# Flow layer: destination rows picked with one stacked bf16 product per tile and summed on the vector engine, with the add-up stage moved one group later

A Trainium2 kernel in raw Bass, reviewed for correctness before it was run.

## The reference

~~~python
import numpy as np
import jax
import jax.numpy as jnp
def _softmax(x, axis=-1):
    return jax.nn.softmax(x, axis=axis)
def _gelu(x):
    return jax.nn.gelu(x, approximate=True)
def _silu(x):
    return jax.nn.silu(x)
def _sigmoid(x):
    return jax.nn.sigmoid(x)
def _layernorm(x, axis=-1, eps=1e-05):
    m = jnp.mean(x, axis=axis, keepdims=True)
    v = jnp.var(x, axis=axis, keepdims=True)
    return (x - m) / jnp.sqrt(v + eps)
def _scatter_add(tgt, idx, src, axis=0):
    return tgt.at[idx].add(src)
def _segment_sum(src, seg, n):
    return jax.ops.segment_sum(src, seg, n)
kernel_name = 'mk_gnn_preln_d4_gnn_r32_1f10a5'
def setup_inputs(seed: int=0):
    np.random.seed(seed)
    _w = jnp.asarray
    def _rec_inputs():
        import jax
        import jax.numpy as jnp
        _gk = jax.random.key(seed)
        x = -0.0005121 + 1.001 * jax.random.normal(jax.random.fold_in(_gk, 1), (3125, 32), jnp.float32)
        _s = jax.random.randint(jax.random.fold_in(_gk, 2), (25000,), 0, 3125, jnp.int32)
        _d = jax.random.randint(jax.random.fold_in(_gk, 3), (25000,), 0, 3125, jnp.int32)
        _loop = jnp.arange(3125, dtype=jnp.int32)
        src = jnp.concatenate([_s, _d, _loop])
        dst = jnp.concatenate([_d, _s, _loop])
        _o = jnp.argsort(dst, stable=True)
        src = src[_o]
        dst = dst[_o]
        edge_attr_16 = 0.000196303 + 1.00016 * jax.random.normal(jax.random.fold_in(_gk, 12), (53125, 16), jnp.float32)
        edge_type_20 = jax.random.randint(jax.random.fold_in(_gk, 14), (53125,), 0, 20, jnp.int32)
        return (x, src, dst, edge_attr_16, edge_type_20)
    x, src, dst, edge_attr_16, edge_type_20 = _rec_inputs()
    def _L0_gnn_setup():
        import jax, jax.numpy as jnp
        import numpy as np
        N = 3125
        E = 50000
        R = 20
        B = 8
        F_IN = 32
        H = 32
        F_OUT = 32
        def _rel_layer(x, src, dst, etypes, V, a, w_loop, bias, activation=None):
            W = jnp.einsum('rb,bio->rio', a, V)
            seg = dst.astype(jnp.int32) * R + etypes.astype(jnp.int32)
            agg = jax.ops.segment_sum(x[src], seg, num_segments=N * R)
            agg = agg.reshape(N, R, -1)
            h = jnp.einsum('nri,rio->no', agg, W) + x @ w_loop + bias
            if activation is not None:
                h = activation(h)
            return h
        key = jax.random.key(seed)
        ks = jax.random.split(key, 10)
        s = 1.0 / np.sqrt(F_IN)
        return {'x': jax.random.normal(ks[0], (N, F_IN), dtype=jnp.float32), 'src': jax.random.randint(ks[1], (E,), 0, N, dtype=jnp.int32), 'dst': jax.random.randint(ks[2], (E,), 0, N, dtype=jnp.int32), 'etypes': jax.random.randint(ks[3], (E,), 0, R, dtype=jnp.int32), 'V1': jax.random.normal(ks[4], (B, F_IN, H), dtype=jnp.float32) * s, 'a1': jax.random.normal(ks[5], (R, B), dtype=jnp.float32) * s, 'loop1': jax.random.normal(ks[6], (F_IN, H), dtype=jnp.float32) * s, 'b1': jnp.zeros((H,), dtype=jnp.float32), 'V2': jax.random.normal(ks[7], (B, H, F_OUT), dtype=jnp.float32) * s, 'a2': jax.random.normal(ks[8], (R, B), dtype=jnp.float32) * s, 'loop2': jax.random.normal(ks[9], (H, F_OUT), dtype=jnp.float32) * s, 'b2': jnp.zeros((F_OUT,), dtype=jnp.float32)}
    _L0_gnn_all = _L0_gnn_setup()
    _L0_gnn_in = {k: v for k, v in _L0_gnn_all.items() if k in ('V1', 'a1', 'loop1', 'b1', 'V2', 'a2', 'loop2', 'b2')}
    del _L0_gnn_all
    def _L1_gnn_setup():
        import jax, jax.numpy as jnp
        import numpy as np
        N_NODES = 50000
        N_EDGES = 50000
        D_FEAT = 32
        key = jax.random.key(seed)
        kx, ke = jax.random.split(key)
        x = jax.random.normal(kx, (N_NODES, D_FEAT), dtype=jnp.float32)
        edge_index = jax.random.randint(ke, (2, N_EDGES), 0, N_NODES, dtype=jnp.int64)
        return {'x': x, 'edge_index': edge_index, 'num_nodes': N_NODES}
    _L1_gnn_all = _L1_gnn_setup()
    _L1_gnn_in = {k: v for k, v in _L1_gnn_all.items() if k in ()}
    del _L1_gnn_all
    def _L2_gnn_setup():
        import jax, jax.numpy as jnp
        import numpy as np
        N_NODES = 50000
        N_EDGES = 50000
        D_NODE = 32
        D_EDGE = 16
        H = 64
        F_OUT = 32
        N_OUT = 32
        def _mlp_params(key, d_in, d_h, d_out):
            k1, k2 = jax.random.split(key)
            s1 = 1.0 / np.sqrt(d_in)
            s2 = 1.0 / np.sqrt(d_h)
            return (jax.random.uniform(k1, (d_in, d_h), jnp.float32, -s1, s1), jnp.zeros((d_h,), jnp.float32), jax.random.uniform(k2, (d_h, d_out), jnp.float32, -s2, s2), jnp.zeros((d_out,), jnp.float32))
        def _mlp(h, W1, b1, W2, b2):
            return jax.nn.relu(jax.nn.relu(h @ W1 + b1) @ W2 + b2)
        key = jax.random.key(seed)
        kx, ke, ka, kf, kb, kn = jax.random.split(key, 6)
        x = jax.random.normal(kx, (N_NODES, D_NODE), jnp.float32)
        edge_index = jax.random.randint(ke, (2, N_EDGES), 0, N_NODES, jnp.int64)
        edge_attr = jax.random.normal(ka, (N_EDGES, D_EDGE), jnp.float32)
        d_flow_in = 2 * D_NODE + D_EDGE
        W1f, b1f, W2f, b2f = _mlp_params(kf, d_flow_in, H, F_OUT)
        W1b, b1b, W2b, b2b = _mlp_params(kb, d_flow_in, H, F_OUT)
        W1n, b1n, W2n, b2n = _mlp_params(kn, 2 * F_OUT, H, N_OUT)
        return dict(x=x, edge_index=edge_index, edge_attr=edge_attr, W1f=W1f, b1f=b1f, W2f=W2f, b2f=b2f, W1b=W1b, b1b=b1b, W2b=W2b, b2b=b2b, W1n=W1n, b1n=b1n, W2n=W2n, b2n=b2n)
    _L2_gnn_all = _L2_gnn_setup()
    _L2_gnn_in = {k: v for k, v in _L2_gnn_all.items() if k in ('W1f', 'b1f', 'W2f', 'b2f', 'W1b', 'b1b', 'W2b', 'b2b', 'W1n', 'b1n', 'W2n', 'b2n')}
    del _L2_gnn_all
    def _L3_gnn_setup():
        import jax, jax.numpy as jnp
        import numpy as np
        N_NODES = 3125
        N_EDGES = 100000
        D_IN = 32
        N_HEADS = 4
        D_HEAD = 8
        key = jax.random.key(seed)
        k1, k2, k3, k4, k5, k6, k7 = jax.random.split(key, 7)
        scale = 1.0 / np.sqrt(D_IN)
        x = jax.random.normal(k1, (N_NODES, D_IN), dtype=jnp.float32)
        Wq = jax.random.normal(k2, (D_IN, N_HEADS * D_HEAD), dtype=jnp.float32) * scale
        Wk = jax.random.normal(k3, (D_IN, N_HEADS * D_HEAD), dtype=jnp.float32) * scale
        Wv = jax.random.normal(k4, (D_IN, N_HEADS * D_HEAD), dtype=jnp.float32) * scale
        Wo = jax.random.normal(k5, (N_HEADS * D_HEAD, D_IN), dtype=jnp.float32) * scale
        src = jax.random.randint(k6, (N_EDGES,), 0, N_NODES)
        dst = jax.random.randint(k7, (N_EDGES,), 0, N_NODES)
        edge_index = jnp.stack([src, dst], axis=0).astype(jnp.int64)
        return {'x': x, 'Wq': Wq, 'Wk': Wk, 'Wv': Wv, 'Wo': Wo, 'edge_index': edge_index}
    _L3_gnn_all = _L3_gnn_setup()
    _L3_gnn_in = {k: v for k, v in _L3_gnn_all.items() if k in ('Wq', 'Wk', 'Wv', 'Wo')}
    del _L3_gnn_all
    return {'x': x, 'src': src, 'dst': dst, 'edge_attr_16': edge_attr_16, 'edge_type_20': edge_type_20, 'L0_gnn_V1': _L0_gnn_in['V1'], 'L0_gnn_a1': _L0_gnn_in['a1'], 'L0_gnn_loop1': _L0_gnn_in['loop1'], 'L0_gnn_b1': _L0_gnn_in['b1'], 'L0_gnn_V2': _L0_gnn_in['V2'], 'L0_gnn_a2': _L0_gnn_in['a2'], 'L0_gnn_loop2': _L0_gnn_in['loop2'], 'L0_gnn_b2': _L0_gnn_in['b2'], 'L2_gnn_W1f': _L2_gnn_in['W1f'], 'L2_gnn_b1f': _L2_gnn_in['b1f'], 'L2_gnn_W2f': _L2_gnn_in['W2f'], 'L2_gnn_b2f': _L2_gnn_in['b2f'], 'L2_gnn_W1b': _L2_gnn_in['W1b'], 'L2_gnn_b1b': _L2_gnn_in['b1b'], 'L2_gnn_W2b': _L2_gnn_in['W2b'], 'L2_gnn_b2b': _L2_gnn_in['b2b'], 'L2_gnn_W1n': _L2_gnn_in['W1n'], 'L2_gnn_b1n': _L2_gnn_in['b1n'], 'L2_gnn_W2n': _L2_gnn_in['W2n'], 'L2_gnn_b2n': _L2_gnn_in['b2n'], 'L3_gnn_Wq': _L3_gnn_in['Wq'], 'L3_gnn_Wk': _L3_gnn_in['Wk'], 'L3_gnn_Wv': _L3_gnn_in['Wv'], 'L3_gnn_Wo': _L3_gnn_in['Wo']}
def reference(x, src, dst, edge_attr_16, edge_type_20, L0_gnn_V1, L0_gnn_a1, L0_gnn_loop1, L0_gnn_b1, L0_gnn_V2, L0_gnn_a2, L0_gnn_loop2, L0_gnn_b2, L2_gnn_W1f, L2_gnn_b1f, L2_gnn_W2f, L2_gnn_b2f, L2_gnn_W1b, L2_gnn_b1b, L2_gnn_W2b, L2_gnn_b2b, L2_gnn_W1n, L2_gnn_b1n, L2_gnn_W2n, L2_gnn_b2n, L3_gnn_Wq, L3_gnn_Wk, L3_gnn_Wv, L3_gnn_Wo):
    import jax
    import jax.numpy as jnp
    def _L0_gnn_ref(x, src, dst, etypes, V1, a1, loop1, b1, V2, a2, loop2, b2):
        import jax, jax.numpy as jnp
        import numpy as np
        N = 3125
        E = 50000
        R = 20
        B = 8
        F_IN = 32
        H = 32
        F_OUT = 32
        def _rel_layer(x, src, dst, etypes, V, a, w_loop, bias, activation=None):
            W = jnp.einsum('rb,bio->rio', a, V)
            seg = dst.astype(jnp.int32) * R + etypes.astype(jnp.int32)
            agg = jax.ops.segment_sum(x[src], seg, num_segments=N * R)
            agg = agg.reshape(N, R, -1)
            h = jnp.einsum('nri,rio->no', agg, W) + x @ w_loop + bias
            if activation is not None:
                h = activation(h)
            return h
        h = _rel_layer(x, src, dst, etypes, V1, a1, loop1, b1, activation=jax.nn.relu)
        h = _rel_layer(h, src, dst, etypes, V2, a2, loop2, b2, activation=None)
        return h
    def _L1_gnn_ref(x, edge_index, num_nodes):
        import jax, jax.numpy as jnp
        import numpy as np
        N_NODES = 50000
        N_EDGES = 50000
        D_FEAT = 32
        src = edge_index[0]
        dst = edge_index[1]
        msgs = x[src]
        out = jax.ops.segment_sum(msgs, dst, num_segments=num_nodes)
        return out
    def _L2_gnn_ref(x, edge_index, edge_attr, W1f, b1f, W2f, b2f, W1b, b1b, W2b, b2b, W1n, b1n, W2n, b2n):
        import jax, jax.numpy as jnp
        import numpy as np
        N_NODES = 50000
        N_EDGES = 50000
        D_NODE = 32
        D_EDGE = 16
        H = 64
        F_OUT = 32
        N_OUT = 32
        def _mlp_params(key, d_in, d_h, d_out):
            k1, k2 = jax.random.split(key)
            s1 = 1.0 / np.sqrt(d_in)
            s2 = 1.0 / np.sqrt(d_h)
            return (jax.random.uniform(k1, (d_in, d_h), jnp.float32, -s1, s1), jnp.zeros((d_h,), jnp.float32), jax.random.uniform(k2, (d_h, d_out), jnp.float32, -s2, s2), jnp.zeros((d_out,), jnp.float32))
        def _mlp(h, W1, b1, W2, b2):
            return jax.nn.relu(jax.nn.relu(h @ W1 + b1) @ W2 + b2)
        past, future = (edge_index[0], edge_index[1])
        x_past = x[past]
        x_future = x[future]
        fwd_in = jnp.concatenate([x_future, x_past, edge_attr], axis=1)
        flow_fwd = _mlp(fwd_in, W1f, b1f, W2f, b2f)
        fwd_agg = jax.ops.segment_sum(flow_fwd, future, num_segments=x.shape[0])
        bwd_in = jnp.concatenate([x_past, x_future, edge_attr], axis=1)
        flow_bwd = _mlp(bwd_in, W1b, b1b, W2b, b2b)
        bwd_agg = jax.ops.segment_sum(flow_bwd, past, num_segments=x.shape[0])
        flow_total = jnp.concatenate([fwd_agg, bwd_agg], axis=1)
        return _mlp(flow_total, W1n, b1n, W2n, b2n)
    def _L3_gnn_ref(x, Wq, Wk, Wv, Wo, edge_index):
        import jax, jax.numpy as jnp
        import numpy as np
        N_NODES = 3125
        N_EDGES = 100000
        D_IN = 32
        N_HEADS = 4
        D_HEAD = 8
        N = x.shape[0]
        src, dst = (edge_index[0], edge_index[1])
        q = (x @ Wq).reshape(N, N_HEADS, D_HEAD)
        k = (x @ Wk).reshape(N, N_HEADS, D_HEAD)
        v = (x @ Wv).reshape(N, N_HEADS, D_HEAD)
        inv_sqrt_d = jnp.asarray(1.0 / np.sqrt(D_HEAD), dtype=x.dtype)
        scores = jnp.einsum('ehd,ehd->eh', q[dst], k[src]) * inv_sqrt_d
        m = jax.ops.segment_max(scores, dst, num_segments=N)
        m = jnp.where(jnp.isfinite(m), m, jnp.zeros_like(m))
        e = jnp.exp(scores - m[dst])
        denom = jax.ops.segment_sum(e, dst, num_segments=N)
        msg = jax.ops.segment_sum(e[:, :, None] * v[src], dst, num_segments=N)
        attn_out = msg / jnp.maximum(denom, 1e-16)[:, :, None]
        out = attn_out.reshape(N, N_HEADS * D_HEAD) @ Wo
        return x + out
    edge_index = jnp.stack([src, dst])
    h = jnp.maximum(_layernorm(x, axis=-1), 0.0)
    x = x + _L0_gnn_ref(h, src, dst, edge_type_20, L0_gnn_V1, L0_gnn_a1, L0_gnn_loop1, L0_gnn_b1, L0_gnn_V2, L0_gnn_a2, L0_gnn_loop2, L0_gnn_b2)
    h = jnp.maximum(_layernorm(x, axis=-1), 0.0)
    x = x + _L1_gnn_ref(h, edge_index, 3125)
    h = jnp.maximum(_layernorm(x, axis=-1), 0.0)
    x = x + _L2_gnn_ref(h, edge_index, edge_attr_16, L2_gnn_W1f, L2_gnn_b1f, L2_gnn_W2f, L2_gnn_b2f, L2_gnn_W1b, L2_gnn_b1b, L2_gnn_W2b, L2_gnn_b2b, L2_gnn_W1n, L2_gnn_b1n, L2_gnn_W2n, L2_gnn_b2n)
    h = jnp.maximum(_layernorm(x, axis=-1), 0.0)
    x = x + _L3_gnn_ref(h, L3_gnn_Wq, L3_gnn_Wk, L3_gnn_Wv, L3_gnn_Wo, edge_index)
    return x
_drawn_inputs = setup_inputs
def setup_inputs(seed=0):
    import zlib
    import numpy as np
    out = dict(_drawn_inputs(seed))
    spreads = {'L0_gnn_b1': (0.0, 0.383),
     'L0_gnn_b2': (0.0, 0.636),
     'L2_gnn_b1f': (0.0, 0.8),
     'L2_gnn_b2f': (0.0, 2.0),
     'L2_gnn_b1b': (0.0, 0.8),
     'L2_gnn_b2b': (0.0, 0.744),
     'L2_gnn_b1n': (0.0, 2.0),
     'L2_gnn_b2n': (0.0, 2.0)}
    factors = {'edge_attr_16': 8.0,
     'L2_gnn_W1f': 4.17,
     'L2_gnn_W2f': 4.681,
     'L2_gnn_W1b': 5.384,
     'L2_gnn_W2b': 3.431,
     'L3_gnn_Wq': 59.58,
     'L3_gnn_Wk': 59.673}
    for name, (base, spread) in spreads.items():
        noise = np.random.default_rng([zlib.crc32(name.encode()), seed]).standard_normal(out[name].shape)
        drawn = base * np.exp(spread * noise) if base else spread * noise
        out[name] = jnp.asarray(drawn.astype(out[name].dtype))
    for name, factor in factors.items():
        out[name] = (out[name] * factor).astype(out[name].dtype)
    return out
~~~

## The kernel before

This version passed the check below.

Parts that the change does not touch are left out, as marked.

~~~python
from contextlib import ExitStack
import concourse.bass as bass
from concourse import mybir
ALU = mybir.AluOpType
ACT = mybir.ActivationFunctionType
F32 = mybir.dt.float32
BF16 = mybir.dt.bfloat16
F16 = mybir.dt.float16
I32 = mybir.dt.int32
U32 = mybir.dt.uint32
AX_X = mybir.AxisListType.X
P = 128
N = 3125
E = 53125
R = 20
NBASIS = 8
F = 32
FE = 16
HID = 64
HEADS, DH = 4, 8
LN_EPS = 1e-5
NB = (N + P - 1) // P
NP_ = NB * P
LAST = N - (NB - 1) * P
EP = P
EC = (E + P - 1) // P
FULL = EC - 1
REST = E - P * FULL
G = 8
BUFS = 5
T = ((E - NB) // P + NB + BUFS * G - 1) // (BUFS * G) * (BUFS * G)
ROUNDS = T // G // BUFS
ONE, DSTL, SRC, TYPE, REC = FE, FE + 1, FE + 2, FE + 3, FE + 4
SB = 4
QJ = (NB // 4) * P + LAST
NEG = -1.0e30
OW = F + HEADS
BANK = 512
class Steps:
    def __init__(self, eng, sem, base=0):
        self.eng, self.sem, self.base, self.count = eng, sem, base, 0
    def done(self, instruction):
        instruction.then_inc(self.sem, 1)
        self.count += 1
        self.eng.wait_ge(self.sem, self.base + self.count)
def pipeline(eng, rounds, step, lag):
    for i in range(rounds):
        for k in range(BUFS):
            step(i, k)
    for k in range(lag):
        step(rounds, k)
def stages(rounds):
    def stage(function, i, k, behind, *more):
        i, k = i + (k - behind) // BUFS, (k - behind) % BUFS
        if not isinstance(i, int) or 0 <= i < rounds:
            function(i, i * BUFS + k, k, *more)
    return stage
def load_aligned(eng, unused, regs, table, first):
    before = first % 4
    eng.load(unused[0:before] + regs, table[:, first - before:first + len(regs)])
def top(x):
    v = x.bitcast(BF16)
    dims = " ".join(f"d{i}" for i in range(1, len(x.shape) - 1))
    v = v.rearrange(f"p {dims} (x two) -> p {dims} x two", two=2)
    return v[(slice(None),) * (len(x.shape)) + (1,)]
def split_parts(dve, v, x):
    v.done(dve.tensor_tensor(x[:, 1], x[:, 0], top(x[:, 0]), ALU.subtract))
    return dve.tensor_tensor(x[:, 2], x[:, 1], top(x[:, 1]), ALU.subtract)
def build(nc, a, out):
    ctx = ExitStack()
    def sb(stack, name, shape, dt=F32):
        return stack.enter_context(nc.sbuf_tensor(name, shape, dt))
    def ps(stack, name, shape, dt=F32):
        return stack.enter_context(nc.psum_tensor(name, shape, dt))
    taken = []
    def sem(stack, name):
        taken.append(stack.enter_context(nc.semaphore(name)))
# ... lines 78 to 89 left out
    with ctx:
        d = {
            "sorted": nc.dram_tensor("sorted_edges", ((T + 1) * P, REC), F32, kind="Internal").ap(),
            "messages": nc.dram_tensor("message_table", (NP_ * R, F), F32, kind="Internal").ap(),
            "nodes": nc.dram_tensor("node_table", (NP_, F), F32, kind="Internal").ap(),
            "type_rows": nc.dram_tensor("type_rows", (T, P), F16, kind="Internal").ap(),
            "src_rows": nc.dram_tensor("source_rows", (T, P), F16, kind="Internal").ap(),
            "kv": nc.dram_tensor("kv_table", (NP_, 2 * F), F32, kind="Internal").ap(),
# ... lines 98 to 122 left out
        s["moved"] = {name: [ctx.enter_context(nc.semaphore(f"{name}_moved{b}")) for b in range(max(BUFS, RBUFS))]
# ... lines 124 to 143 left out
def sort_edges(nc, a, s, d, sb, ps, sem, second):
    with ExitStack() as st:
# ... lines 146 to 153 left out
        with ExitStack() as st2:
# ... lines 155 to 183 left out
            with nc.Block() as block:
# ... lines 185 to 231 left out
                def _(act):
                    act.wait_ge(staged, 96)
                    act.copy(stage[:, :, SRC], src[:]).then_inc(records_staged, 1)
                    act.copy(stage[:, :, TYPE], typ[:]).then_inc(records_staged, 1)
                @block.vector
                def _(dve):
# ... lines 238 to 266 left out
                    v.done(dve.scalar_tensor_tensor(out=off[:], in0=off[:], scalar=float(P),
                                                    in1=pcnt[0:EP, NB:2 * NB], op0=ALU.mult, op1=ALU.add))
                    dve.tensor_tensor(off[:], off[:], run[:, 0:NB], ALU.subtract).then_inc(cols, 1)
                    dve.wait_ge(cols, 1)
                    v.done(dve.tensor_scalar(off[:], off[:], -1.0, None, ALU.add))
                    dve.wait_ge(cols, 2)
                    v.done(dve.tensor_copy(uptoc[:], pcol[0:NB, 0:1]))
                    dve.wait_ge(consts, 11)
# ... lines 275 to 301 left out
                def _(pe):
# ... lines 303 to 305 left out
                    pe.matmul(pcnt[:, NB:2 * NB], below[0:EP, :], cnt[:], start=False, stop=True,
                              skip_group_check=True).then_inc(counts_ready, 1)
                    pe.wait_ge(cols, 1)
                    pe.matmul(pcol[0:NB, 0:1], upto[0:1, :], s["ones"][0:1, 0:1], start=True, stop=True)\
                        .then_inc(cols, 1)
                    pe.wait_ge(tmap, 1)
                    pe.matmul(pdb[0:1, 0:T], s["ones"][0:NB, 0:1], past, start=True, stop=True)\
# ... lines 313 to 367 left out
PARTS = 4
PT_ = T // PARTS
# ... lines 370 to 409 left out
def transpose_nodes(pe, s, pt, h_ready, turned, taken):
    pe.wait_ge(h_ready, 1)
    for c in range((NB + 3) // 4):
# ... lines 413 to 417 left out
        last.then_inc(turned, 1)
def copy_transposed(eng, copy, s, pt, turned, taken):
    for c in range((NB + 3) // 4):
        n = min(4 * P, NP_ - 4 * P * c)
        eng.wait_ge(turned, c + 1)
        copy(s["hT"][0:F, 4 * P * c:4 * P * c + n], pt[c % 2][0:F, 0:n]).then_inc(taken, 1)
TURNS = (NB + 3) // 4
def relation_weights(a, s, sb, sem, st, layer):
    V = sb(st, f"basis{layer}", [F, NBASIS, F])
    coef = sb(st, f"coef{layer}", [F, R * NBASIS])
    W = sb(st, f"w_rel{layer}", [F, R, F])
    Wt = s["w_term"]
    w_in, wstep, w_ready = (sem(st, f"{n}{layer}") for n in ("w_in", "wsteps", "w_ready"))
    def load(sp):
        sp.dma_start(V[:], a[f"L0_gnn_V{layer}"].rearrange("b i o -> i b o")).then_inc(w_in, 16)
        sp.dma_start(coef[:], a[f"L0_gnn_a{layer}"].rearrange("(z r) b -> z (r b)", z=1)
# ... lines 434 to 447 left out
def table_stage(nc, a, s, d, sb, ps, sem, st, layer, W, w_ready):
# ... lines 449 to 483 left out
    def act_part(act, beside=lambda b: None):
        if layer == 1:
            norm_scalar(act, s, ln_var, ln_std)
        for b in range(NB):
            act.wait_ge(made, b + 1)
            if b >= 2:
                act.wait_ge(out[b % 2], 16 * (b // 2))
            act.copy(y[b % 2][:, half:2 * half], py[b % 2][1][:, 0:half]).then_inc(got[1], 1)
            beside(b)
    def pe_part(pe):
# ... lines 494 to 506 left out
RG, RPT, RBUFS = 11, 3, 6
RGT = RG - RPT
RGROUPS = T // RG
assert RGROUPS * RG == T
RW = RPT * P
MIDDLE = NP_ // 2
CHUNKS = (T + P - 1) // P
FIFTHS = 5
# ... lines 515 to 545 left out
def add_up_pass(nc, a, s, d, sb, ps, sem, k, init, finish):
    name = f"rel{k}"
    with ExitStack() as st:
        acc = ps(st, f"{name}_acc", [P, 2 * BANK])
        parts = init(st, acc)
        with ExitStack() as st1:
# ... lines 552 to 561 left out
            V = sb(st1, f"{name}_basis_parts", [3 * F, 3, F * NBASIS])
# ... lines 563 to 579 left out
            with nc.Block() as block:
# ... lines 581 to 692 left out
                def _(act):
                    for g in range(RGROUPS):
                        act.wait_ge(pick_done, g + 1)
                        if g >= 2:
                            act.wait_ge(z_done, g - 1)
                        act.copy(gT[g % 2][:], pp[g % 2][0:3 * F, 0:RW]).then_inc(pick_taken, 1)
                        act.wait_ge(coef_done, g + 1)
                        if g >= 2:
# ... lines 701 to 822 left out
def sum_layer(nc, a, s, d, sb, ps, sem, more):
# ... lines 824 to 826 left out
    GT = G - PT
    with ExitStack() as st:
# ... lines 829 to 833 left out
        with ExitStack() as st2:
# ... lines 835 to 850 left out
            with nc.Block() as block:
# ... lines 852 to 909 left out
                def _(act):
                    for g in range(rounds * bufs):
                        act.wait_ge(pick_done, g + 1)
                        if g >= 2:
                            act.wait_ge(turn_done, g - 1)
                        act.copy(turned[g % 2][:], pp[g % 2][0:3 * F, 0:PT * P]).then_inc(pick_taken, 1)
                        act.wait_ge(turn_done, g + 1)
                        if g >= 2:
                            act.wait_ge(used, g - 1)
                        act.copy(picked[g % 2][:], pt[:, 0:PT * 3 * F]).then_inc(turn_taken, 1)
                @block.tensor
                def _(pe):
                    pe.wait_ge(zeroed, 2)
                    clear_acc(pe, s, zeros, [acc[:, 0:BANK], acc[:, BANK:2 * BANK]])
                    regs = [[pe.alloc_register(f"sum_col{i}{t}") for t in range(G)] for i in range(3)]
                    unused = [pe.alloc_register(f"sum_unused{i}") for i in range(3)]
                    def add(g, t, hot, rhs):
                        col = pe.snap(regs[g % 3][t], min_val=0, max_val=(NB - 1) * F)
                        for x in rhs:
                            last = pe.matmul(acc[:, bass.ds(col, F)], hot, x, start=False, stop=True,
                                             skip_group_check=True)
                        return last
                    def pick(g):
                        load_aligned(pe, unused, regs[g % 3], s["dcol"][0:1, 0, :], g * G)
                        pe.wait_ge(which_ready, g + 1)
                        if g >= 2:
                            pe.wait_ge(pick_taken, g - 1)
                        for c in range(NB):
                            last = pe.matmul(pp[g % 2][0:3 * F, 0:PT * P], hs[:, c].rearrange("p k f -> p (k f)"),
                                             which[g % 2][:, c, :], start=(c == 0), stop=(c == NB - 1))
                        last.then_inc(pick_done, 1)
# ... lines 941 to 955 left out
                    def picked_rows(g):
# ... lines 957 to 961 left out
                        last.then_inc(used, 1)
                    groups = rounds * bufs
                    pick(0)
                    for g in range(groups):
# ... lines 966 to 976 left out
XW = 2 * F + FE + 1
# ... lines 978 to 1027 left out
        v.done(dve.tensor_scalar(si2[:], si2[:], 3, None, ALU.bitwise_and))
        v.done(dve.tensor_copy(sf[:], si2[:]))
        for q in range(4):
            dve.scalar_tensor_tensor(out=f["qm"][:, :, q], in0=sf[:], scalar=float(q), in1=s["rec"][:, :, ONE],
                                     op0=ALU.is_equal, op1=ALU.mult)
    def pool_part(pool):
        pool.iota(f["iotaj"][:], pattern=[[1, QJ]], base=0, channel_multiplier=0,
                  allow_small_or_imprecise_dtypes=True).then_inc(const, 1)
    return f, {"sp": sp_part, "dve": dve_part, "pool": pool_part}
def flow_layer(nc, a, s, d, sb, ps, sem, front):
    G = 4
    rounds = T // G // BUFS
    stage = stages(rounds)
    with ExitStack() as st:
        W1, W2, b2, Wn1, bn1, Wn2, total, zeros, iotaj, srcj, qm = (
            front[n] for n in ("W1", "W2", "b2", "Wn1", "bn1", "Wn2", "total", "zeros", "iotaj", "srcj", "qm"))
        back = sb(st, "backward_sums", [P, QJ])
        accF = ps(st, "flow_acc_fwd", [P, 2 * BANK])
        accB = ps(st, "flow_acc_bwd", [P, 2 * BANK])
        with ExitStack() as st2:
            ibuf = [sb(st2, f"flow_index{b}", [P, G], U32) for b in range(BUFS)]
            hot = [sb(st2, f"flow_onehot{b}", [P, G, P], BF16) for b in range(BUFS)]
            X = [sb(st2, f"flow_x{b}", [P, G, XW]) for b in range(BUFS)]
            OT = sb(st2, "flow_onehot_turned", [P, G, P], BF16)
            hpart = sb(st2, "flow_h_parts", [P, 3, NB * F])
            XT = sb(st2, "flow_x_turned", [XW, G * P])
            H = sb(st2, "flow_hidden", [2 * HID, G * P])
            M = [sb(st2, f"flow_messages{b}", [P, 3, G, 2 * F]) for b in range(BUFS)]
            S = [sb(st2, f"flow_by_q{b}", [P, G, 3, 4 * F], BF16) for b in range(BUFS)]
            J = [sb(st2, f"flow_onehot_j{b}", [P, G, QJ], BF16) for b in range(BUFS)]
            pOT = ps(st2, "p_onehot_turned", [P, 2 * BANK], BF16)
            pXT = ps(st2, "p_x_turned", [P, BANK])
            pH = ps(st2, "p_hidden", [P, BANK])
            pQ = ps(st2, "p_dst_rows", [P, BANK])
            (h_parts, vs, indexed, hot_ready, used, go, ot_done, ot_copied, q_done, q_copied, ea_copied, xt_done,
             xt_copied, h_done, hid_ready, m_done, ms, msg_ready, m_taken) = (
                sem(st2, f"flow_{n}") for n in
                ("h_parts", "steps", "indexed", "hot_ready", "used", "waits", "ot_done", "ot_copied", "q_done",
                 "q_copied", "ea_copied", "xt_done", "xt_copied", "h_done", "hid_ready", "m_done", "mstep",
                 "msg_ready", "m_taken"))
            gathered = s["moved"]["flow"]
            with nc.Block() as block:
                @block.gpsimd
                def _(pool):
                    with pool.Fori(0, rounds) as i:
                        for b in range(BUFS):
                            pool.wait_ge(indexed, i * BUFS + b + 1)
                            pool.sem_inc(go, 1)
                            for t in range(G):
                                pool.indirect_dma_start(
                                    out=X[b][:, t, 0:F], out_offset=None, in_=d["nodes"],
                                    in_offset=bass.IndirectOffsetOnAxis(ap=ibuf[b][:, t:t + 1], axis=0))\
                                    .then_inc(gathered[b], 16)
                @block.vector
                def _(dve):
                    v = Steps(dve, vs)
                    v.done(dve.tensor_copy(hpart[:, 0], s["h"][:]))
                    split_parts(dve, v, hpart[:]).then_inc(h_parts, 1)
                    MS = 3
                    def indices_and_onehots(i, g, b):
                        dve.wait_ge(used, g + 1)
                        dve.tensor_copy(ibuf[b][:], s["idx_src"][:, bass.ds(g * G, G)]).then_inc(indexed, 1)
                        for t in range(G):
                            last = dve.tensor_scalar(hot[b][:, t, :], s["iotab"][:],
                                                     s["dstl"][:, bass.ds(g * G + t, 1)], None, ALU.is_equal)
                        last.then_inc(hot_ready, 1)
                    def source_onehot(g, b, t):
                        dve.tensor_scalar(J[b][:, t, :], iotaj[:], srcj[:, bass.ds(g * G + t, 1)], None, ALU.is_equal)
                    def messages(i, g, b):
                        dve.wait_ge(m_done, g + 1)
                        dve.tensor_tensor(M[b][:, 0], pH[:, 0:2 * G * F].rearrange("p (t f) -> p t f", f=2 * F),
                                          b2[:].unsqueeze(1).to_broadcast([P, G, 2 * F]), ALU.add).then_inc(m_taken, 1)
                        source_onehot(g, b, 0)
                        dve.wait_ge(m_taken, g + 2)
                        dve.tensor_scalar(M[b][:, 0], M[b][:, 0], 0.0, None, ALU.max).then_inc(ms, 1)
                        source_onehot(g, b, 1)
                        dve.wait_ge(ms, g * MS + 1)
                        dve.tensor_tensor(M[b][:, 1], M[b][:, 0], top(M[b][:, 0]), ALU.subtract).then_inc(ms, 1)
                        source_onehot(g, b, 2)
                        dve.wait_ge(ms, g * MS + 2)
                        dve.tensor_tensor(M[b][:, 2], M[b][:, 1], top(M[b][:, 1]), ALU.subtract).then_inc(ms, 1)
                        source_onehot(g, b, 3)
                        for k in range(3):
                            if k == 2:
                                dve.wait_ge(ms, g * MS + MS)
                            last = dve.tensor_tensor(
                                S[b][:, :, k, :].rearrange("p t (q f) -> p t q f", q=4),
                                top(M[b][:, k])[:, :, F:2 * F].unsqueeze(2).to_broadcast([P, G, 4, F]),
                                qm[:, bass.ds(g * G, G), :].unsqueeze(3).to_broadcast([P, G, 4, F]), ALU.mult)
                        last.then_inc(msg_ready, 1)
                    def step(i, k):
                        stage(indices_and_onehots, i, k, 0)
                        stage(messages, i, k, 2)
                    pipeline(dve, rounds, step, 2)
                @block.scalar
                def _(act):
                    def edges(i, g, b):
                        act.wait_ge(xt_done, g + 1)
                        act.copy(X[b][:, :, 2 * F:XW], s["rec"][:, bass.ds(g * G, G), 0:FE + 1]).then_inc(ea_copied, 1)
                    def onehots(i, g, b):
                        act.wait_ge(ot_done, g + 1)
                        act.copy(OT[:].rearrange("p t e -> p (t e)"), pOT[:, 0:G * P]).then_inc(ot_copied, 1)
                    def hidden(i, g, b):
                        act.wait_ge(h_done, g + 1)
                        act.activation(H[:], pH[:], ACT.Relu).then_inc(hid_ready, 1)
                    def destinations(i, g, b):
                        act.wait_ge(q_done, g + 1)
                        act.copy(X[b][:, :, F:2 * F], pQ[:, 0:G * F].rearrange("p (t f) -> p t f", f=F))\
                            .then_inc(q_copied, 1)
                    def inputs(i, g, b):
                        act.wait_ge(xt_done, g + 1 + BUFS)
                        act.copy(XT[:], pXT[0:XW, :]).then_inc(xt_copied, 1)
                    def step(i, k):
                        stage(onehots, i, k, 0)
                        stage(hidden, i, k, 1)
                        stage(edges, i, k, 0)
                        stage(destinations, i, k, 0)
                        stage(inputs, i, k, 0)
                    pipeline(act, rounds, step, 1)
                @block.tensor
                def _(pe):
                    regs = [[pe.alloc_register(f"flow_col{b}{t}") for t in range(G)] for b in range(BUFS)]
                    cols = {}
                    def turn_onehots(i, g, b):
                        pe.wait_ge(hot_ready, g + 1)
                        for t in range(G):
                            last = pe.transpose(pOT[:, t * P:(t + 1) * P], hot[b][:, t, :], s["identb"][:])
                        last.then_inc(ot_done, 1)
                    def pick_destinations(i, g, b, products):
                        if products[0] == 0:
                            pe.load(regs[b], s["dcol"][0:1, 0, bass.ds(g * G, G)])
                            pe.wait_ge(ot_copied, g + 1)
                        for n in products:
                            t, k = divmod(n, 3)
                            if k == 0:
                                cols[b, t] = pe.snap(regs[b][t], min_val=0, max_val=(NB - 1) * F)
                            last = pe.matmul(pQ[:, t * F:(t + 1) * F], OT[:, t, :],
                                             top(hpart[:])[:, k, bass.ds(cols[b, t], F)], start=(k == 0), stop=(k == 2))
                        if products[-1] == 3 * G - 1:
                            last.then_inc(q_done, 1)
                    def turn_inputs(i, g, b):
                        pe.wait_ge(gathered[b], i * (16 * G) + 16 * G)
                        pe.wait_ge(q_copied, g + 1)
                        pe.wait_ge(ea_copied, g + 1)
                        for t in range(G):
                            last = pe.transpose(pXT[0:XW, t * P:(t + 1) * P], X[b][:, t, :], s["ident"][:])
                        last.then_inc(xt_done, 1)
                    def first_products(i, g, b):
                        pe.wait_ge(xt_copied, g + 1)
                        pe.wait_ge(m_taken, g + 1)
                        pe.matmul(pH[:], W1[:], XT[:], start=True, stop=True).then_inc(h_done, 1)
                    def second_products(i, g, b):
                        pe.wait_ge(hid_ready, g + 1)
                        for t in range(G):
                            last = pe.matmul(pH[:, 2 * t * F:2 * (t + 1) * F], H[:, t * P:(t + 1) * P], W2[:],
                                             start=True, stop=True)
                        last.then_inc(m_done, 1)
                    def add_up(i, g, b, products):
                        if products[0] == 0:
                            pe.wait_ge(msg_ready, g + 1)
                        for n in products:
                            t, k = divmod(n, 3)
                            pe.matmul(accF[:, bass.ds(cols[b, t], F)], hot[b][:, t, :], top(M[b][:])[:, k, t, 0:F],
                                      start=False, stop=True, skip_group_check=True)
                            for lo, hi in ((0, BANK), (BANK, QJ)):
                                last = pe.matmul(accB[:, lo:hi], S[b][:, t, k, :],
                                                 J[b][:, t, lo:hi], start=False, stop=True, skip_group_check=True)
                        if products[-1] == 3 * G - 1:
                            last.then_inc(used, 1)
                    pe.wait_ge(h_parts, 1)
                    pe.sem_inc(used, BUFS)
                    pe.sem_inc(xt_done, BUFS)
                    pe.sem_inc(m_taken, 1)
                    clear_acc(pe, s, zeros, [x[:, i * BANK:(i + 1) * BANK] for x in (accF, accB) for i in range(2)])
                    def step(i, k):
                        stage(turn_onehots, i, k, 0)
                        stage(first_products, i, k, 1)
                        stage(add_up, i, k, 2, (0, 1, 2))
                        stage(second_products, i, k, 1)
                        for n in range(6):
                            stage(add_up, i, k, 2, (3 + n,))
                            stage(pick_destinations, i, k, 0, (2 * n, 2 * n + 1))
                        stage(add_up, i, k, 2, (9,))
                        stage(turn_inputs, i, k, 0)
                        stage(add_up, i, k, 2, (10, 11))
                    pipeline(pe, rounds, step, 2)
        with ExitStack() as st2:
            FT = [sb(st2, f"flow_total_turned{i}", [2 * F, 4 * P]) for i in range(2)]
            HT = sb(st2, "node_hidden", [HID + 1, TURNS * 4 * P])
            px = [ps(st2, f"p_node{i}", [P, BANK]) for i in range(2)]
            po = ps(st2, "p_node_out", [P, 2 * BANK])
            vs, b_ready, b_turned, b_taken, t_turned, t_taken, h_done, h_ready, o_done, ln_var, ln_std, x_ready, h_out = (
                sem(st2, f"node_{n}") for n in ("steps", "back_ready", "back_turned", "back_taken", "turned", "taken",
                                                "hidden_done", "hidden_ready", "out_done", "ln_var", "ln_std",
                                                "x_ready", "h_out"))
            with nc.Block() as block:
                @block.vector
                def _(dve):
                    v = Steps(dve, vs)
                    dve.tensor_copy(back[:], accB[:, 0:QJ]).then_inc(b_ready, 1)
                    v.done(dve.tensor_copy(total[:, :, 0:F], accF[:, 0:NB * F].rearrange("p (b f) -> p b f", f=F)))
                    for c in range(TURNS):
                        n = P if c < TURNS - 1 else LAST
                        q = min(4, NB - 4 * c)
                        dve.wait_ge(b_turned, c + 1)
                        dve.tensor_copy(total[0:n, 4 * c:4 * c + q, F:2 * F],
                                        px[c % 2][0:n, 0:q * F].rearrange("p (b f) -> p b f", f=F)).then_inc(b_taken, 1)
                    for c in range(TURNS):
                        n = min(4, NB - 4 * c) * P
                        dve.wait_ge(t_turned, c + 1)
# ... lines 1238 to 1287 left out
def attention_layer(nc, a, s, d, out, sb, ps, sem):
    with ExitStack() as st:
# ... lines 1290 to 1292 left out
        O = sb(st, "tile_sums", [P, T, OW])
# ... lines 1294 to 1297 left out
        with ExitStack() as st2:
# ... lines 1299 to 1303 left out
            pp = [ps(st2, f"p_att_qkv{i}", [P, BANK]) for i in range(2)]
            turned, taken, q_done, q_taken, kv_out, kv_taken, h_ready, pre = (
                sem(st2, f"att_{n}") for n in
                ("turned", "taken", "qkv_done", "q_taken", "kv_out", "kv_taken", "h_ready", "prepared"))
            with nc.Block() as block:
                @block.gpsimd
                def _(pool):
# ... lines 1311 to 1315 left out
                    for n in range(3 * HEADS):
                        pool.wait_ge(pre, n + 3)
                        k, h = divmod(n, HEADS)
                        pool.affine_select(out=pick[:], in_=pick[:], compare_op=ALU.not_equal, fill=1.0,
                                           base=-k * G * HEADS - h, pattern=[[-HEADS, G], [0, P]],
# ... lines 1321 to 1323 left out
                def _(sp):
                    for i, n in enumerate(("Wq", "Wk", "Wv")):
                        sp.dma_start(Wp[:, i * F:(i + 1) * F], a[f"L3_gnn_{n}"]).then_inc(w_in, 16)
                    sp.dma_start(Wo[:], a["L3_gnn_Wo"]).then_inc(w_in, 16)
# ... lines 1328 to 1332 left out
                def _(dve):
                    dve.sem_inc(h_ready, 1)
                    copy_transposed(dve, dve.tensor_copy, s, pt, turned, taken)
                    for c in range(TURNS):
                        n = min(4, NB - 4 * c)
                        dve.wait_ge(q_done, c + 1)
                        dve.tensor_copy(kv[:, 8 * F * c:8 * F * c + 2 * F * n].rearrange("p (b f) -> p b f", b=n),
                                        pp[c % 2][:, 0:3 * F * n].rearrange("p (b f) -> p b f", b=n)[:, :, F:3 * F])\
# ... lines 1341 to 1345 left out
                    v = Steps(dve, qs)
                    v.done(split_parts(dve, v, q[:]))
                    dve.wait_ge(pre, 3)
                    dve.tensor_reduce(only[:], heads[:], AX_X, ALU.add)
                @block.tensor
                def _(pe):
# ... lines 1352 to 1354 left out
                    for c in range(TURNS):
# ... lines 1356 to 1358 left out
                        for b in range(4 * c, min(4 * c + 4, NB)):
                            last = pe.matmul(pp[c % 2][:, 3 * F * (b % 4):3 * F * (b % 4 + 1)],
                                             s["hT"][0:F, b * P:(b + 1) * P], Wp[:], start=True, stop=True)
                        last.then_inc(q_done, 1)
        with ExitStack() as st2:
            PR = 4
            ibuf = [sb(st2, f"att_index{b}", [P, G], U32) for b in range(BUFS)]
            hot = [sb(st2, f"att_onehot{b}", [P, G, P], BF16) for b in range(BUFS)]
            KV = [sb(st2, f"att_kv_rows{b}", [P, G, 2 * F]) for b in range(BUFS)]
            OT = [sb(st2, f"att_onehot_turned{b}", [P, G, P], BF16) for b in range(BUFS)]
# ... lines 1369 to 1381 left out
            (indexed, hot_ready, go, ot_done, ot_copied, q_done, vs, parts_ready, parts_turned, parts_copied,
             score_done, max_ready, rows_done, gap_ready, e_ready, msg_ready, o_done, o_copied, max_kept, go_pe,
             tparts_ready, mparts_ready, ts, mst, row_ready) = (
                sem(st2, f"attp_{n}") for n in
                ("indexed", "hot_ready", "waits", "ot_done", "ot_copied", "q_done", "steps", "parts_ready",
                 "parts_turned", "parts_copied", "score_done", "max_ready", "rows_done", "gap_ready", "e_ready",
                 "msg_ready", "o_done", "o_copied", "max_kept", "tensor_waits",
# ... lines 1389 to 1391 left out
            with nc.Block() as block:
# ... lines 1393 to 1404 left out
                def _(dve):
                    VS = 3
                    def indices(i, g, b):
                        dve.tensor_copy(ibuf[b][:], s["idx_src"][:, bass.ds(g * G, G)]).then_inc(indexed, 1)
                    def onehots(i, g, b):
                        dve.wait_ge(o_done, g + 1)
# ... lines 1411 to 1414 left out
                    def scores(i, g, b):
                        v = Steps(dve, vs, g * VS)
                        dve.wait_ge(gathered[b], i * (16 * G) + 16 * G)
                        dve.wait_ge(q_done, g + 1)
                        v.done(dve.tensor_tensor(prod[:], pQ[:, 0:G * F].rearrange("p (t f) -> p t f", f=F),
                                                 KV[b][:, :, 0:F], ALU.mult))
                        v.done(dve.tensor_reduce(sc[b][:, 0].rearrange("p t h -> p (t h)"),
                                                 prod[:].rearrange("p t (h e) -> p (t h) e", e=DH), AX_X, ALU.add))
                        split_parts(dve, v, sc[b][:]).then_inc(parts_ready, 1)
                        assert v.count == VS
                    def maxima(i, g, b, tiles):
                        if tiles[0] == 0:
                            dve.wait_ge(max_kept, g + 1)
                        for t in tiles:
                            dve.wait_ge(score_done, g * G + t + 1)
                            dve.tensor_reduce(tm[b][:, 0, t, :], pR[t % PR][:].rearrange("p (h e) -> p h e", h=HEADS),
                                              AX_X, ALU.max).then_inc(max_ready, 1)
                    def maxima_parts(i, g, b):
                        dve.wait_ge(max_ready, g * G + G + PR)
                        split_parts(dve, Steps(dve, ts, g), tm[b][:]).then_inc(tparts_ready, 1)
                    def gaps(i, g, b):
                        dve.wait_ge(rows_done, g + 1)
# ... lines 1437 to 1439 left out
                        dve.wait_ge(row_ready, g + 1)
                        dve.tensor_tensor(gap[:], sc[b][:, 0], rowmax[:], ALU.subtract).then_inc(gap_ready, 1)
                    def messages(i, g, b):
                        dve.wait_ge(e_ready, g + 1)
                        v = Steps(dve, mst, g * 2)
                        v.done(dve.tensor_tensor(msg[b][:, 0, :, 0:F].rearrange("p t (h e) -> p t h e", e=DH),
                                                 KV[b][:, :, F:2 * F].rearrange("p t (h e) -> p t h e", e=DH),
                                                 msg[b][:, 0, :, F:OW].unsqueeze(3).to_broadcast([P, G, HEADS, DH]),
                                                 ALU.mult))
                        split_parts(dve, v, msg[b][:]).then_inc(mparts_ready, 1)
                    def step(i, k):
                        stage(indices, i, k, 0)
                        stage(maxima, i, k, 2, range(0, G // 2))
# ... lines 1453 to 1460 left out
                def _(act):
                    def masks(i, g, b):
                        act.wait_ge(ot_done, g + 1)
                        flat = lambda x: x[:].rearrange("p t e -> p (t e)")
                        act.copy(flat(OT[b]), pOT[:]).then_inc(ot_copied, 1)
                        act.activation(flat(away[b]), pOT[:], ACT.Identity, scale=-NEG, bias=negb[:, 0:1])\
                            .then_inc(ot_copied, 1)
                    def parts(i, g, b):
                        act.wait_ge(parts_turned, g + 1)
# ... lines 1470 to 1476 left out
                    def keep_maxima(i, g, b):
                        act.wait_ge(max_ready, g * G + G + PR)
                        act.copy(tmax[:, bass.ds(g * G, G), :], tm[b][:, 0]).then_inc(max_kept, 1)
                    def keep_sums(i, g, b):
                        act.wait_ge(o_done, g + 1 + BUFS)
                        act.copy(O[:, bass.ds(g * G, G), :].rearrange("p t w -> p (t w)"), pO[:, 0:G * OW])\
                            .then_inc(o_copied, 1)
                    act.sem_inc(max_kept, BUFS)
                    def step(i, k):
                        stage(exponentials, i, k, 3)
                        stage(masks, i, k, 0)
# ... lines 1488 to 1492 left out
                def _(pe):
# ... lines 1494 to 1501 left out
                    def pick_q(i, g, b, tiles):
                        if tiles[0] == 0:
                            pe.wait_ge(ot_copied, g * 2 + 2)
                        for t in tiles:
                            c = pe.snap(regs[t], min_val=0, max_val=(NB - 1) * F)
# ... lines 1507 to 1509 left out
                        if tiles[-1] == G - 1:
                            last.then_inc(q_done, 1)
                    def turn_parts(i, g, b):
                        pe.wait_ge(parts_ready, g + 1)
# ... lines 1514 to 1525 left out
                    def pick_maxima(i, g, b):
# ... lines 1527 to 1531 left out
                        last.then_inc(rows_done, 1)
                    def add_up(i, g, b):
                        pe.wait_ge(mparts_ready, g + 1)
                        for t in range(G):
# ... lines 1536 to 1541 left out
                    pe.sem_inc(max_ready, PR)
                    def step(i, k):
                        for t in range(G // 2):
                            stage(masked_scores, i, k, 2, t)
# ... lines 1546 to 1556 left out
        with ExitStack() as st2:
# ... lines 1558 to 1572 left out
            with nc.Block() as block:
                @block.vector
                def _(dve):
# ... lines 1576 to 1583 left out
                    v.done(last)
                    dve.tensor_tensor(w[:], tmax[:], m2[:].rearrange("p h t -> p t h"), ALU.subtract).then_inc(gap, 1)
                    dve.wait_ge(wexp, 1)
                    for lo in range(0, T, T // 2):
# ... lines 1588 to 1643 left out
_INS = ["x", "src", "dst", "edge_attr_16", "edge_type_20",
# ... lines 1645 to 1648 left out
def kernel(**inputs):
# ... lines 1650 to 1654 left out
    for name in _INS:
        array = np.ascontiguousarray(inputs[name])
        arrays[f"in_{name}"] = array
        aps[name] = nc.dram_tensor(f"in_{name}", array.shape, mybir.dt.from_np(array.dtype), kind="ExternalInput").ap()
    out = nc.dram_tensor("out_x", (N, F), F32, kind="ExternalOutput").ap()
# ... lines 1660 to 1662 left out
~~~

## The change

The change cuts the tensor engine's work for fetching destination rows. The three bf16 parts of `h` are stacked side by side in `hs`, so one 96-column matmul per tile replaces three 32-column matmuls that accumulate. The vector engine then sums the three parts out of `pQ` straight into `X`, inside `messages` of the group before, which takes that copy off the scalar engine. The message add-up on the tensor engine moves from two groups behind to three, so that the vector engine has time to finish.

~~~diff
--- before.py
+++ after.py
@@ -1048,9 +1048,9 @@
             ibuf = [sb(st2, f"flow_index{b}", [P, G], U32) for b in range(BUFS)]
             hot = [sb(st2, f"flow_onehot{b}", [P, G, P], BF16) for b in range(BUFS)]
             X = [sb(st2, f"flow_x{b}", [P, G, XW]) for b in range(BUFS)]
             OT = sb(st2, "flow_onehot_turned", [P, G, P], BF16)
-            hpart = sb(st2, "flow_h_parts", [P, 3, NB * F])
+            hs = sb(st2, "flow_h_stack", [P, NB, 3, F], BF16)
             XT = sb(st2, "flow_x_turned", [XW, G * P])
             H = sb(st2, "flow_hidden", [2 * HID, G * P])
             M = [sb(st2, f"flow_messages{b}", [P, 3, G, 2 * F]) for b in range(BUFS)]
             S = [sb(st2, f"flow_by_q{b}", [P, G, 3, 4 * F], BF16) for b in range(BUFS)]
@@ -1080,10 +1080,13 @@
                                     .then_inc(gathered[b], 16)
                 @block.vector
                 def _(dve):
                     v = Steps(dve, vs)
-                    v.done(dve.tensor_copy(hpart[:, 0], s["h"][:]))
-                    split_parts(dve, v, hpart[:]).then_inc(h_parts, 1)
+                    v.done(dve.tensor_tensor(s["xc"][:], s["h"][:], top(s["h"][:]), ALU.subtract))
+                    v.done(dve.tensor_tensor(s["sq"][:], s["xc"][:], top(s["xc"][:]), ALU.subtract))
+                    for j, n in enumerate(("h", "xc", "sq")):
+                        last = dve.tensor_copy(hs[:, :, j, :], top(s[n][:]).rearrange("p (b f) -> p b f", f=F))
+                    last.then_inc(h_parts, 1)
                     MS = 3
                     def indices_and_onehots(i, g, b):
                         dve.wait_ge(used, g + 1)
                         dve.tensor_copy(ibuf[b][:], s["idx_src"][:, bass.ds(g * G, G)]).then_inc(indexed, 1)
@@ -1092,13 +1095,21 @@
                                                      s["dstl"][:, bass.ds(g * G + t, 1)], None, ALU.is_equal)
                         last.then_inc(hot_ready, 1)
                     def source_onehot(g, b, t):
                         dve.tensor_scalar(J[b][:, t, :], iotaj[:], srcj[:, bass.ds(g * G + t, 1)], None, ALU.is_equal)
+                    def destinations(i, g, b):
+                        dve.wait_ge(xt_done, g + 1)
+                        dve.wait_ge(q_done, g + 1)
+                        dve.tensor_reduce(X[b][:, :, F:2 * F], pQ[:, 0:3 * G * F]
+                                          .rearrange("p (t k f) -> p t f k", k=3, f=F), AX_X, ALU.add)\
+                            .then_inc(q_copied, 1)
                     def messages(i, g, b):
                         dve.wait_ge(m_done, g + 1)
                         dve.tensor_tensor(M[b][:, 0], pH[:, 0:2 * G * F].rearrange("p (t f) -> p t f", f=2 * F),
                                           b2[:].unsqueeze(1).to_broadcast([P, G, 2 * F]), ALU.add).then_inc(m_taken, 1)
                         source_onehot(g, b, 0)
+                        if g + 1 < T // G:
+                            destinations(i, g + 1, (b + 1) % BUFS)
                         dve.wait_ge(m_taken, g + 2)
                         dve.tensor_scalar(M[b][:, 0], M[b][:, 0], 0.0, None, ALU.max).then_inc(ms, 1)
                         source_onehot(g, b, 1)
                         dve.wait_ge(ms, g * MS + 1)
@@ -1116,8 +1127,10 @@
                                 qm[:, bass.ds(g * G, G), :].unsqueeze(3).to_broadcast([P, G, 4, F]), ALU.mult)
                         last.then_inc(msg_ready, 1)
                     def step(i, k):
                         stage(indices_and_onehots, i, k, 0)
+                        if (i, k) == (0, 1):
+                            destinations(0, 0, 0)
                         stage(messages, i, k, 2)
                     pipeline(dve, rounds, step, 2)
                 @block.scalar
                 def _(act):
@@ -1129,20 +1142,15 @@
                         act.copy(OT[:].rearrange("p t e -> p (t e)"), pOT[:, 0:G * P]).then_inc(ot_copied, 1)
                     def hidden(i, g, b):
                         act.wait_ge(h_done, g + 1)
                         act.activation(H[:], pH[:], ACT.Relu).then_inc(hid_ready, 1)
-                    def destinations(i, g, b):
-                        act.wait_ge(q_done, g + 1)
-                        act.copy(X[b][:, :, F:2 * F], pQ[:, 0:G * F].rearrange("p (t f) -> p t f", f=F))\
-                            .then_inc(q_copied, 1)
                     def inputs(i, g, b):
                         act.wait_ge(xt_done, g + 1 + BUFS)
                         act.copy(XT[:], pXT[0:XW, :]).then_inc(xt_copied, 1)
                     def step(i, k):
                         stage(onehots, i, k, 0)
                         stage(hidden, i, k, 1)
                         stage(edges, i, k, 0)
-                        stage(destinations, i, k, 0)
                         stage(inputs, i, k, 0)
                     pipeline(act, rounds, step, 1)
                 @block.tensor
                 def _(pe):
@@ -1152,20 +1160,17 @@
                         pe.wait_ge(hot_ready, g + 1)
                         for t in range(G):
                             last = pe.transpose(pOT[:, t * P:(t + 1) * P], hot[b][:, t, :], s["identb"][:])
                         last.then_inc(ot_done, 1)
-                    def pick_destinations(i, g, b, products):
-                        if products[0] == 0:
-                            pe.load(regs[b], s["dcol"][0:1, 0, bass.ds(g * G, G)])
-                            pe.wait_ge(ot_copied, g + 1)
-                        for n in products:
-                            t, k = divmod(n, 3)
-                            if k == 0:
-                                cols[b, t] = pe.snap(regs[b][t], min_val=0, max_val=(NB - 1) * F)
-                            last = pe.matmul(pQ[:, t * F:(t + 1) * F], OT[:, t, :],
-                                             top(hpart[:])[:, k, bass.ds(cols[b, t], F)], start=(k == 0), stop=(k == 2))
-                        if products[-1] == 3 * G - 1:
-                            last.then_inc(q_done, 1)
+                    def pick_destinations(i, g, b):
+                        pe.load(regs[b], s["dcol"][0:1, 0, bass.ds(g * G, G)])
+                        pe.wait_ge(ot_copied, g + 1)
+                        for t in range(G):
+                            cols[b, t] = pe.snap(regs[b][t], min_val=0, max_val=(NB - 1) * F)
+                            last = pe.matmul(pQ[:, t * 3 * F:(t + 1) * 3 * F], OT[:, t, :],
+                                             hs[:].rearrange("p b k f -> p (b k f)")[:, bass.ds(cols[b, t] * 3, 3 * F)],
+                                             start=True, stop=True)
+                        last.then_inc(q_done, 1)
                     def turn_inputs(i, g, b):
                         pe.wait_ge(gathered[b], i * (16 * G) + 16 * G)
                         pe.wait_ge(q_copied, g + 1)
                         pe.wait_ge(ea_copied, g + 1)
@@ -1201,17 +1206,15 @@
                     clear_acc(pe, s, zeros, [x[:, i * BANK:(i + 1) * BANK] for x in (accF, accB) for i in range(2)])
                     def step(i, k):
                         stage(turn_onehots, i, k, 0)
                         stage(first_products, i, k, 1)
-                        stage(add_up, i, k, 2, (0, 1, 2))
+                        stage(add_up, i, k, 3, (0, 1, 2))
                         stage(second_products, i, k, 1)
-                        for n in range(6):
-                            stage(add_up, i, k, 2, (3 + n,))
-                            stage(pick_destinations, i, k, 0, (2 * n, 2 * n + 1))
-                        stage(add_up, i, k, 2, (9,))
+                        stage(pick_destinations, i, k, 0)
+                        stage(add_up, i, k, 3, (3, 4, 5, 6, 7, 8, 9))
                         stage(turn_inputs, i, k, 0)
-                        stage(add_up, i, k, 2, (10, 11))
-                    pipeline(pe, rounds, step, 2)
+                        stage(add_up, i, k, 3, (10, 11))
+                    pipeline(pe, rounds, step, 3)
         with ExitStack() as st2:
             FT = [sb(st2, f"flow_total_turned{i}", [2 * F, 4 * P]) for i in range(2)]
             HT = sb(st2, "node_hidden", [HID + 1, TURNS * 4 * P])
             px = [ps(st2, f"p_node{i}", [P, BANK]) for i in range(2)]
~~~

## The check

The check is the build for the chip, then a run in the instruction-level simulator with its race detector on. The run must end, and the outputs must be finite and agree with the reference within bounds. The ways it can end:

A. it passes
B. a data race: two accesses to the same memory (SBUF, PSUM or DRAM) that nothing orders, a PSUM bank conflict among them
C. a semaphore race: a wait that different increments can meet, or an increment or clear that is not ordered with a wait and can change what the wait sees
D. deadlock or hang: instructions wait on each other for ever, whether the build finds the cycle, the simulator stops, or the run times out
E. NaN or inf turns up in an output or on the way
F. wrong values: finite, but they differ from the reference by more than the check allows
G. a read of memory that was never written or still holds another tile's data, or an access out of bounds
H. the build refuses the kernel: no space, an operand or instruction that the hardware rules do not allow, or a check of the builder such as low-precision accumulation
I. the chip stops the program with an error

## The review, before the run

Constants: `T` = 440, `G` = 4, `BUFS` = 5, so there are 22 rounds and 110 groups. All engines but gpsimd are unrolled in Python. Step n names the n-th call of `step`.

**Deadlock (highest risk).**
- `turn_inputs(n-1)` in tensor step n-1 waits for `q_copied` >= n. That increment comes from `destinations(n-1)`, inside `messages(n-2)` in vector step n, so the tensor engine waits on a later vector step.
- Vector step n first runs `indices_and_onehots(n)`, which waits for `used` >= n+1. With 5 preloaded, that needs `add_up(n-5)`. At lag 3 it ends in tensor step n-2, so there is no cycle.
- `messages(n-2)` needs `m_done` >= n-1. `second_products(n-2)` gives it in tensor step n-1, ahead of `turn_inputs`.
- `destinations(n-1)` needs `q_done` >= n. `pick_destinations(n-1)` gives it, also ahead of `turn_inputs`.
- `add_up(n-4)` in tensor step n-1 needs `messages(n-4)`, from vector step n-2.
- Scalar step n-1 runs `onehots`, `hidden(n-2)`, `edges`, `inputs`; the first three wait only on an earlier part of tensor step n-1 or before, and `inputs`, which comes last, waits on `turn_inputs(n-1)` itself.

**Start and end.**
- `destinations(0, 0, 0)` runs in vector step 1 and waits for `pick_destinations(0)` in tensor step 0. `messages(0)` in vector step 2 supplies group 1.
- `g + 1 < T // G` stops after group 109, so `q_copied` gets 110 increments for 110 waits.
- Tensor lag steps 110 to 112 run `add_up` for 107, 108 and 109. The slices (0..2), (3..9) and (10, 11) cover all 12 products once, and the last increments `used`.

**`pQ`.** The tensor engine writes it and the vector engine now reads it. `pick_destinations(n)` follows `turn_inputs(n-1)`, which waited for `q_copied` >= n, so the read is over before the next write. 4 × 96 = 384 fp32 columns fit one bank. Each matmul has `start=True, stop=True`; clearing the bank's written bits leaves other columns' data intact, as the Trainium skill's PSUM page says, and nothing accumulates here.

**`X[b]`.** The new writer waits for `xt_done` >= g+1. With 5 preloaded, this is the completion of `turn_inputs(g-5)`. Gather, vector engine and scalar engine write disjoint columns 0:32, 32:64 and 64:81. Interleaved unordered writes already existed in the passing version.

**Later add-up and buffer reuse.** `hot`, `M`, `S`, `J` and `ibuf` are rewritten only after the `used` wait for `add_up(g-5)`. `regs[b]` is reloaded in tensor step g+5, after `add_up(g)` in step g+3. `pH`, `H`, `XT`, `OT`, `pOT` and `pXT` keep their old ordering.

**Stack build.** The two subtractions each use `v.done`. The three copies follow in order, and the last increments `h_parts`, the idiom `hot_ready` already uses. `xc` and `sq` are scratch here, and no other shown engine part of this block reads them.

**Indices.** `dcol` holds block × 32, at most 768. Times 3 gives block × 96, at most 2304, and 2304 + 96 = 2400 = 25 × 3 × 32, exactly the row of `hs`. The reduce reads `p (t k f) -> p t f k` over the innermost k, matching the matmul's (k f) layout, with three free dimensions.

**Numerics.** Truncation gives 8 + 8 + 8 significant bits. A one-hot product selects each part exactly, and fp32 hi + mid + lo restores `h`.

**Space.** `hs` takes 4800 bytes per partition against 9600 for `hpart`. PSUM remains at 8 banks.

**Least trusted.** `s["xc"]` and `s["sq"]` are allocated outside the shown lines. They must be fp32, two-dimensional [P, 800], and dead at this point. The names suggest layer-norm scratch. Next is register pressure on the tensor engine: snapped columns live one group longer and `cols[b, t] * 3` is an extra expression. The old strided bf16 access at `cols` already put a run-time column in a matmul operand, and three distinct addresses per tile become one.

A 0.88, B 0.03, C 0.01, D 0.02, E 0.005, F 0.02, G 0.005, H 0.025, I 0.005

Forecast: A.

## The result

The version passed the check. It also gave the right result on a Trainium2 chip.

## Which parts matter

Each of these was run through the same check:

- the change without its part at lines 1120 to 1136 (from `stage(messages, i, k, 2)`) of the kernel before: deadlocked ("DeadlockException: Deadlock detected! / simulate(): machine quiescent with 19 timeline(s) still parked — deadlock: /   core 0 I-26818: parked on SemWait { wait: SyncWait { sync_type: semaphore, id: 166, ant_name: Some("flow_indexed"), wait_mode: sem_ge_reg, wait_value: None, wait_reg: Some("Pool_tmp_26815") }, receive_overhead_ns: 8 }")

## Why

The version passed the check and gave the right result on the chip. One run with a part left out tests the riskiest place, the first trip of the new hand-over.

**The first group.** The destination rows of a group are now written on the vector engine, inside `messages` of the group before: `destinations(i, g + 1, (b + 1) % BUFS)`. Group 0 has no group before it. It is covered by `if (i, k) == (0, 1):` with `destinations(0, 0, 0)`, placed before `stage(messages, i, k, 2)`.

The part left out in the run begins at that line. By line count it covers this first call and the deletion of the scalar engine's `destinations` function; the deletion of its call lies a few lines further on. The variant then has no one to write group 0, and the run deadlocked.

In code order on the tensor engine, `turn_inputs(0)` comes in step 0, and `second_products(0)`, which raises `m_done`, in step 1. On the vector engine, `messages(0)` comes in step 2, after index copies 0 to 2. So `turn_inputs(0)` waits for `q_copied` >= 1, whose first increment is now inside `messages(0)`. That in turn waits for `m_done` >= 1, which lies behind `turn_inputs(0)`.

The printed waiter, "flow_indexed" on Pool, fits this count. The vector engine has raised `indexed` three times and Pool needs a fourth for its next group. Pool is a follower, not the cause.

**The steady state.** Tensor step n-1 holds `turn_inputs(n-1)`, which needs `q_copied` >= n from vector step n. That step first waits for `used` >= n+1. Five increments are preloaded, so it needs `add_up(n-5)`, which at lag 3 ends in tensor step n-2. No cycle remains.

A lag of 4 with five buffers would close one. `add_up(n-5)` would then end in tensor step n-1, and its last slice, `(10, 11)`, follows `turn_inputs(n-1)` there (counted, not run). At lag 2 the same count finds no cycle (not run).

**The last group.** `if g + 1 < T // G:` stops the hand-over after group 109. With the first call, `q_copied` gets 110 increments for 110 groups.

**`pQ` and `X`.** The next `pick_destinations` follows a `turn_inputs` that waited for `q_copied`, so the vector engine has read `pQ` before it is overwritten. The write into `X[b][:, :, F:2 * F]` waits for `xt_done` >= g+1, which with five preloaded means the transpose of group g-5. The gather and the scalar engine write other columns.

**Layout and numbers.** `hs` is block, part, feature, so a block starts at `cols[b, t] * 3`. The highest start is 24 × 32 × 3 = 2304, and 96 more columns end exactly at 2400. The sum uses `"p (t k f) -> p t f k"`, which matches. Reading the columns as `(t f k)` there instead would add unrelated features (not run). Each part carries 8 significant bits, and the fp32 sum of the three restores `h`.

**Not settled.** `xc` and `sq` are allocated outside the printed lines. The pass supports their reuse as scratch, but no run isolates it. The only variant removes the first call; the later lag, the stack and the reduce were not tested apart.

## On a chip

The version also gave the right result on a Trainium2 chip, so the simulator's pass was borne out there in the run reported. The Trainium skill's VectorE page warns that a same-engine read after a write can be stale on silicon without a wait; by the code, the two subtractions that feed the stack are each waited for through `v.done`. Whether the change saves time is not shown.

## The review in hindsight

The review was right, and the step that decided it was following `q_copied` back to its new producer under "Deadlock" and "Start and end". It placed `turn_inputs(n-1)` and `messages(n-2)` by step and set the lag-3 add-up against the five preloaded `used` increments. It then noted that "`destinations(0, 0, 0)` runs in vector step 1" and that "`messages(0)` in vector step 2 supplies group 1".

That first call is what the reported run shows to be necessary. The review counted it among the 110 increments, but did not say what happens without it: `turn_inputs(0)` stands before `second_products(0)` on the tensor engine, so the two engines would wait on each other. It also did not work out how much lag the five buffers allow; by the same count, a lag of 4 would close a cycle. These are omissions, not errors. Its least-trusted place, the reuse of `xc` and `sq`, turned out harmless.

## What to carry to other kernels

When the producer of a group's data moves into the work of the group before, look for the group that has no predecessor and for the one that has no successor, and count increments against waits over all groups. Here leaving out the one start-up call deadlocked the kernel. Place each wait and its increment by step on every in-order engine before saying who waits for whom. The semaphore named in a deadlock message may belong to an engine that is only waiting downstream.
